# A change to a kernel

A Trainium2 kernel in raw Bass. Each change is traced through the code before it is run; then its result is given, and at the end why.

## The inputs

The reference program's inputs, by name, type and shape:

~~~text
x: float32 [3327, 512]
adj: int32 [3327, 3327]
L0_gnn_w_self: float32 [512, 512]
L0_gnn_w_neigh: float32 [512, 512]
L1_gnn_W: float32 [512, 512]
L1_gnn_a: float32 [256, 1]
L2_gnn_W_lin: float32 [512, 512]
L2_gnn_attn_w: float32 [128]
L3_gnn_W_self: float32 [512, 512]
L3_gnn_b_self: float32 [512]
L3_gnn_W_nb: float32 [512, 512]
L3_gnn_b_nb: float32 [512]
L3_gnn_W_comb: float32 [1024, 512]
L3_gnn_b_comb: float32 [512]
~~~

## The kernel

This version passes the check below. Parts that the changes do not touch are left out, as marked.

~~~python
import concourse.bass as bass
from concourse import mybir
from contextlib import ExitStack
P = 128
N, D = 3327, 512
T = (N + P - 1) // P
NP = T * P
TAIL = N - (T - 1) * P
SPLIT = 120
K = D // P
HALF = NP // 2
CT = 4
CW = CT * P
# ... lines 14 to 20 stand in the diff
BF16 = mybir.dt.bfloat16
# ... lines 22 to 27 stand in the diff
class Chain:
    def __init__(self, eng, sem, per_step=0, step=0):
        self.eng, self.sem, self.at, self.per, self.n = eng, sem, step * per_step, per_step, 0
    def __call__(self, ins):
        self.n += 1
        ins.then_inc(self.sem, 1)
        self.eng.wait_ge(self.sem, self.at + self.n)
    def done(self):
        assert self.n == self.per, (self.n, self.per)
def warm(t):
    return t >= 2
def in_pairs(n, body):
    for t in range(n):
        body(t, t % 2)
def in_fours(n, body):
    for s in range(n):
        body(s, s % 4)
# ... lines 45 to 50 stand in the diff
    def __init__(self, nc, ctx, x, adj, w):
        def sb(name, shape, dt=F32):
            return ctx.enter_context(nc.sbuf_tensor("l0_" + name, shape, dt, side="right"))
        def sem(name):
            return ctx.enter_context(nc.semaphore("l0_" + name))
        self.x, self.adj, self.w = x, adj, w
        self.rows = [sb(f"rows{i}", [P, HALF], I32) for i in range(2)]
        self.x0row = sb("x0row", [P, NP])
        self.w0 = sb("w0", [P, K, D])
        self.w1 = sb("w1", [P, K, D])
        self.avec = sb("avec", [P, D // 2])
        self.nrow = sb("nrow", [P, D])
        self.xin = [sb(f"xin{i}", [P, D]) for i in range(2)]
        self.consts_in, self.x0_in = sem("consts_in"), sem("x0_in")
        self.folds_stored = sem("folds_stored")
        self.rows_in = [sem(f"rows_in{i}") for i in range(2)]
        self.x_in = [sem(f"x_in{i}") for i in range(2)]
    def load(self, sp):
# ... lines 69 to 76 stand in the diff
def weights_block(nc, w, scr, ident, ones, first, done_with):
    with ExitStack() as ctx:
        def sb(name, shape, dt=F32):
            return ctx.enter_context(nc.sbuf_tensor("w_" + name, shape, dt))
        def sem(name):
            done_with.append(nc.alloc_semaphore("w_" + name))
            return done_with[-1]
# ... lines 84 to 100 left out
        loaded, consts, matrix_done, bank_read, chain = (
            sem("loaded"), sem("consts"), sem("matrix_done"), sem("bank_read"), sem("chain"))
# ... lines 103 to 111 left out
        def _(sp):
            def rows(ap):
                return ap.rearrange("(k p) c -> p k c", p=P)
            w_comb = rows(w["L3_gnn_W_comb"])
            for i, n in enumerate(folded):
                sp.dma_start(src[n][:], rows(w[n])).then_inc(mat_in[n], 16)
                sp.dma_start(comb[:, i * K:(i + 1) * K, :], w_comb[:, i * K:(i + 1) * K, :]).then_inc(comb_in[i], 16)
            for n in turned:
                sp.dma_start(src[n][:], rows(w[n])).then_inc(mat_in[n], 16)
            sp.dma_start(wneigh[:], rows(w["L0_gnn_w_neigh"])).then_inc(loaded, 16)
# ... lines 122 to 134 left out
        def _(act):
            tail = (T - 1) * P
            x0_in = w["x"][0:tail, 0:1].rearrange("(t p) a -> p (t a)", p=P)
            with nc.allow_non_contiguous_dma("the first column of x, a row of it to a partition"):
                act.dma_start(x0col[:, 0:T - 1], x0_in).then_inc(x0col_in, 16)
                act.wait_ge(x0col_zero, 1)
                for lo, hi in ((0, SPLIT), (SPLIT, TAIL)):
                    act.dma_start(x0col[lo:hi, T - 1:T], w["x"][tail + lo:tail + hi, 0:1]).then_inc(x0col_in, 16)
            for c in range(NCH):
                w0 = chunk_tiles(c) * P
                act.wait_ge(x0_done, c + 1)
                nc.scalar.copy(first.x0row[:, c * CW:c * CW + w0], px0[c % 2][:, 0:w0]).then_inc(first.x0_in, 1)
        @block.gpsimd
        def _(pool):
# ... lines 149 to 152 left out
            nc.gpsimd.memset(ones[:], 1.0).then_inc(consts, 1)
# ... lines 154 to 212 left out
        def _(dve):
            link = Chain(dve, chain)
# ... lines 215 to 223 left out
            link(nc.vector.reduce_sum(nsum[:], wneigh[:], AX.X))
            for k in range(K):
                last = nc.vector.tensor_scalar(ndiag[:, k, :], ident[:], nsum[:, k:k + 1], None, ALU.mult)
            last.then_inc(diag_ready, 1)
            dve.wait_ge(matrix_done, m + 1)
            nc.vector.tensor_tensor(bias[:], ps[m % 2][:], bcomb[:], ALU.add).then_inc(bank_read, 1)
# ... lines 230 to 232 left out
def layer0_block(nc, x, adj, first, scr, ident, adjT, h, scores, degree, hmean, ones):
    H, d = 4, 128
    with ExitStack() as ctx:
        def sb(name, shape, dt=F32):
            return ctx.enter_context(nc.sbuf_tensor("l0_" + name, shape, dt))
        def pb(name, shape, dt=F32):
            return ctx.enter_context(nc.psum_tensor("l0_" + name, shape, dt))
        def sem(name):
            return ctx.enter_context(nc.semaphore("l0_" + name))
# ... lines 242 to 256 stand in the diff
        mv = sb("mv", [P, 2])
# ... lines 258 to 338 stand in the diff
                if exists(j - 1):
                    late(j - 1, 1 - b)
            skewed(body)
            for b in range(2):
                pool.wait_ge(x1_stored[b], 16 * (T // 2))
# ... lines 344 to 360 stand in the diff
                    pe.wait_ge(xT_ready, t)
                for k in range(K):
                    last = nc.tensor.transpose(p_x[:, k * P:(k + 1) * P], xin[b][:, k * P:(k + 1) * P], ident[:])
                last.then_inc(px_done, 1)
            def project0(t):
                pe.wait_ge(xT_ready, t + 1)
                if not (t == 0):
                    pe.wait_ge(y_read, t)
                for k in range(K):
                    last = nc.tensor.matmul(p_y[:], xT[:, k, :], w0[:, k, :], start=(k == 0), stop=(k == K - 1))
                last.then_inc(y_done, 1)
            def transpose1(t, b):
                pe.wait_ge(x1_ready, t + 1)
                if not (t == 0):
                    pe.wait_ge(x1T_ready, t)
                for k in range(K):
                    last = nc.tensor.transpose(p_x1[:, k * P:(k + 1) * P], x1[b][:, k * P:(k + 1) * P], ident[:])
                last.then_inc(px1_done, 1)
            def project1(t):
                pe.wait_ge(x1T_ready, t + 1)
                if not (t == 0):
                    pe.wait_ge(h_ready, t)
                for k in range(K):
# ... lines 384 to 427 stand in the diff
                    act.wait_ge(y_done, t)
                nc.scalar.copy(xT[:].rearrange("p k c -> p (k c)"), p_x[:]).then_inc(xT_ready, 1)
            def turned1(t):
# ... lines 431 to 437 stand in the diff
            def projected(t):
# ... lines 439 to 446 stand in the diff
                if exists(j - 1):
                    turned1(j - 1)
# ... lines 449 to 456 stand in the diff
                    root(j)
# ... lines 458 to 468 stand in the diff
                if hf == 0 and warm(t):
                    dve.wait_ge(s_ready, t - 1)
# ... lines 471 to 484 stand in the diff
                    nc.vector.memset(rows[hf][96:P, :], 0).then_inc(last_pad, 1)
            def head_scores(t):
                dve.wait_ge(h_ready, t + 1)
                for k in range(2 * H):
                    last = nc.vector.scalar_tensor_tensor(
                        out=prod[:, k * d:(k + 1) * d], in0=h[:, t, k % H, 0:d], scalar=1.0,
                        in1=avec[:, k // H * d:(k // H + 1) * d], op0=ALU.mult, op1=ALU.mult,
                        accum_out=scores[:, bass.ds(t, 1), k])
                last.then_inc(score_done, 1)
                dve.wait_ge(score_done, t + 1)
            def norm(t, b):
                first = t == 0
                link = Chain(dve, chain, 2, t)
                res = x1[b]
                if warm(t):
# ... lines 500 to 502 left out
                nc.vector.scalar_tensor_tensor(out=s[:], in0=degree[:, bass.ds(t, 1)], scalar=1.0, in1=s1[b][:],
                                               op0=ALU.min, op1=ALU.mult).then_inc(s_guarded, 1)
                dve.wait_ge(s_guarded, t + 1)
# ... lines 506 to 508 left out
                nc.vector.scalar_tensor_tensor(out=res[:], in0=nrow[:], scalar=s[:], in1=p_y[:],
                                               op0=ALU.mult, op1=ALU.add).then_inc(y_read, 1)
                dve.wait_ge(y_read, t + 1)
                nc.vector.scalar_tensor_tensor(out=res[:], in0=res[:], scalar=0.0, in1=xin[b][:],
                                               op0=ALU.max, op1=ALU.add).then_inc(res_done, 1)
# ... lines 514 to 516 left out
                link(nc.vector.bn_aggr(mv[:], st[:]))
                nc.vector.tensor_scalar(ve[:], mv[:, 1:2], EPS, None, ALU.add).then_inc(var_ready, 1)
                link.done()
            def scale(t, b):
                res = x1[b]
                dve.wait_ge(std_ready, t + 1)
                nc.vector.reciprocal(rstd[:], sd[:]).then_inc(rstd_ready, 1)
                dve.wait_ge(rstd_ready, t + 1)
                nc.vector.tensor_scalar(x1[b][:], res[:], mv[:, 0:1], rstd[:], ALU.subtract,
                                        ALU.mult).then_inc(x1_ready, 1)
            def body(j, b):
                if exists(j + 2):
                    sums(j + 2, b, 0)
                if exists(j - 2):
                    head_scores(j - 2)
                if exists(j):
                    norm(j, b)
                if exists(j + 2):
                    sums(j + 2, b, 1)
                if exists(j):
# ... lines 537 to 542 stand in the diff
    def __init__(self, nc, ctx, tag, H, x_old, x_new, rho_rows, ident, h, scores, extra, mean):
        self.nc, self.ctx, self.tag, self.H, self.d = nc, ctx, tag, H, D // H
        self.ident, self.h, self.scores, self.extra, self.mean = ident, h, scores, extra, mean
        self.rho_rows = rho_rows
        self.x_in_t = x_old.rearrange("(t p) c -> t p c", p=P)
        self.x_out_t = x_new.rearrange("(t p) c -> t p c", p=P)
        self.parts = [(i, min(P, H * T - i)) for i in range(0, H * T, P)]
        sb, sem = self.sb, self.sem
# ... lines 551 to 553 left out
        self.xin = [sb(f"xin{i}", [P, D]) for i in range(2)]
# ... lines 555 to 559 left out
        (self.smax_ready, self.smax_all_ready, self.args_ready, self.exps_ready, self.rhoT_done,
         self.rhoT_out, self.rho_stored, self.hB_ready, self.chain, self.const_ready) = (
            sem(n) for n in ("smax_ready", "smax_all_ready", "args_ready", "exps_ready", "rhoT_done",
                             "rhoT_out", "rho_stored", "hB_ready", "chain", "const_ready"))
        self.hB0_ready = sem("hB0_ready")
        self.x_in = [sem(f"x_in{i}") for i in range(2)]
# ... lines 566 to 570 left out
    def sb(self, name, shape, dt=F32):
        return self.ctx.enter_context(self.nc.sbuf_tensor(self.tag + name, shape, dt))
    def sem(self, name):
        return self.ctx.enter_context(self.nc.semaphore(self.tag + name))
    def vector_factors(self, dve):
        nc, H, scores = self.nc, self.H, self.scores
        link = Chain(dve, self.chain)
# ... lines 578 to 581 left out
        nc.vector.reduce_max(self.smax[:], sj.rearrange("p t h -> p h t"), AX.X).then_inc(self.smax_ready, 1)
# ... lines 583 to 594 left out
    def tensor_rho(self, pe, bank):
        pe.wait_ge(self.exps_ready, 3)
        flat = self.rho[:].rearrange("p h t -> p (h t)")
        for i, (r0, n) in enumerate(self.parts):
            self.nc.tensor.transpose(bank[0:n, i * P:(i + 1) * P], flat[:, r0:r0 + n],
                                     self.ident[:]).then_inc(self.rhoT_done, 1)
# ... lines 601 to 613 left out
    def pool_top(self, pool):
        pool.wait_ge(self.smax_ready, 1)
        self.nc.gpsimd.partition_all_reduce(self.smax_all[:], self.smax[:], P,
                                            bass.bass_isa.ReduceOp.max).then_inc(self.smax_all_ready, 1)
        pool.wait_ge(self.const_ready, 1)
    def vector_scale(self, dve):
        h = self.h
        self.nc.vector.tensor_tensor(h[:, :, 0, :], h[:, :, 0, :], self.Bj[:, :, 0:1].to_broadcast([P, T, self.d + 1]),
                                     ALU.mult).then_inc(self.hB0_ready, 1)
# ... lines 623 to 665 left out
    def scalar_tile(self, act, n, i=0):
# ... lines 667 to 669 left out
        link = Chain(act, self.act_chain, 4, n)
# ... lines 671 to 696 left out
class Projection2:
    STORED = AT1[-2]
    def __init__(self, nc, ctx, layer1, free_bank, attn_w, w2t, ident, h, scores):
        self.nc, self.layer1, self.ident, self.h, self.scores = nc, layer1, ident, h, scores
        self.H, self.d, self.attn_w, self.w2t, self.x_t = 8, 64, attn_w, w2t, layer1.x_out_t
        def sb(name, shape):
            return ctx.enter_context(nc.sbuf_tensor("p2_" + name, shape, F32))
        def pb(name):
            return ctx.enter_context(nc.psum_tensor("p2_" + name, [P, D], F32))
        def sem(name):
            return ctx.enter_context(nc.semaphore("p2_" + name))
        self.w2, self.avec, self.prod = sb("w2", [P, K, D]), sb("avec", [P, 2 * self.d]), sb("prod", [P, 2 * D])
        self.xin = [sb(f"xin{i}", [P, D]) for i in range(2)]
        self.xT = [sb(f"xT{i}", [P, K, P]) for i in range(2)]
        self.p_x, self.p_h = [free_bank, pb("px1")], [pb("ph0"), pb("ph1")]
        self.consts_in, self.px_done, self.xT_ready, self.h_done, self.h_ready, self.prod_ready, self.score_done = (
            sem(n) for n in ("consts_in", "px_done", "xT_ready", "h_done", "h_ready", "prod_ready", "score_done"))
        self.x_in = [sem(f"x_in{i}") for i in range(2)]
# ... lines 715 to 731 left out
    def tensor(self, pe):
        nc, p_x, p_h, xin, xT = self.nc, self.p_x, self.p_h, self.xin, self.xT
# ... lines 734 to 754 left out
    def vector(self, dve):
        nc, H, d, h, prod = self.nc, self.H, self.d, self.h, self.prod
        nc.vector.memset(h[:, :, :, d:d + 1], 1.0)
        def head_scores(t):
            dve.wait_ge(self.h_ready, t + 1)
            for k in range(2):
                nc.vector.tensor_tensor(prod[:, k * D:(k + 1) * D].rearrange("p (h d) -> p h d", d=d), h[:, t, :, 0:d],
                                        self.avec[:, k * d:(k + 1) * d].unsqueeze(1).to_broadcast([P, H, d]),
                                        ALU.mult).then_inc(self.prod_ready, 1)
            dve.wait_ge(self.prod_ready, 2 * t + 2)
            nc.vector.reduce_sum(self.scores[:, t, 0:2 * H], prod[:].rearrange("p (h d) -> p h d", d=d),
                                 AX.X).then_inc(self.score_done, 1)
            dve.wait_ge(self.score_done, t + 1)
        def copy_h(t, b):
            dve.wait_ge(self.h_done, t + 1)
            nc.vector.tensor_copy(h[:, t, :, 0:d],
                                  self.p_h[b][:].rearrange("p (h d) -> p h d", d=d)).then_inc(self.h_ready, 1)
# ... lines 772 to 785 left out
def attention1_block(nc, scr, ident, adjT, h, h_next, scores, empty, hmean, attn_w):
# ... lines 787 to 789 left out
    with ExitStack() as ctx:
        A = Attention(nc, ctx, "a1_", H, scr["x1"], scr["x2"], scr["rho"], ident, h, scores, empty, hmean)
# ... lines 792 to 798 left out
        w_ready, w_free, att_ready = A.sem("w_ready"), A.sem("w_free"), A.sem("att_ready")
# ... lines 800 to 802 left out
        def _(sp):
            A.sync_rho(sp)
            def chunk(c):
                w = SIZE1[c]
                for head in range(H):
                    if c > 0 or head >= 2:
                        sp.wait_ge(w_ready, T * (H * c + head - 1))
# ... lines 810 to 819 left out
        def _(dve):
# ... lines 821 to 824 left out
            for c in range(NCH):
                w, i0 = SIZE1[c] * P, AT1[c] * P
                for head in range(H):
                    dve.wait_ge(rho_in[head % 2], 32 * c + 16 * (head // 2) + 16)
                    for j in range(T):
                        n = T * (H * c + head) + j
# ... lines 831 to 837 stand in the diff
        def _(pe):
            A.tensor_rho(pe, p_rho)
            for c in range(NCH):
                for head in range(H):
                    bank = acc[head % 2]
                    for j in range(T):
# ... lines 844 to 850 left out
                        pe.wait_ge(w_ready, n + 1)
                        for m, (i0, cnt) in enumerate(banks):
                            for i in range(i0, min(i0 + cnt, SIZE1[c])):
                                last = nc.tensor.matmul(
                                    bank[m][:, (i - i0) * (d + 1):(i - i0 + 1) * (d + 1)],
                                    wgt[n % W][:, i * P:(i + 1) * P], h[:, j, head, :],
                                    start=(j == 0 and i == i0), stop=(j == T - 1), skip_group_check=True)
# ... lines 858 to 885 left out
class Factors2:
    def __init__(self, nc, ctx, H, ident, scores, rho_rows):
        self.nc, self.H, self.ident, self.scores, self.rho_rows = nc, H, ident, scores, rho_rows
        self.parts = [(i, min(P, H * T - i)) for i in range(0, H * T, P)]
        def sb(name, shape):
            return ctx.enter_context(nc.sbuf_tensor("f2_" + name, shape, F32))
        def sem(name):
            return ctx.enter_context(nc.semaphore("f2_" + name))
        self.Bj, self.qj, self.rho = sb("Bj", [P, T, H]), sb("qj", [P, T, H]), sb("rho", [P, H, T])
        self.smax, self.smax_all = sb("smax", [P, H]), sb("smax_all", [P, H])
        self.rows = sb("rows", [P, len(self.parts) * P])
# ... lines 897 to 900 left out
    def vector(self, dve, bank):
        nc, H, scores = self.nc, self.H, self.scores
        sj, si = scores[:, :, H:2 * H], scores[:, :, 0:H]
        nc.vector.reduce_max(self.smax[:], sj.rearrange("p t h -> p h t"), AX.X).then_inc(self.smax_ready, 1)
        dve.wait_ge(self.smax_all_ready, 1)
        top = self.smax_all[:].unsqueeze(1).to_broadcast([P, T, H])
        nc.vector.tensor_tensor(si, si, top, ALU.add).then_inc(self.chain, 1)
        nc.vector.tensor_tensor(sj, sj, top, ALU.subtract).then_inc(self.chain, 1)
        dve.wait_ge(self.chain, 2)
        nc.vector.tensor_scalar(si, si, 1.0 - SLOPE, 60.0, ALU.mult, ALU.min).then_inc(self.args_ready, 1)
# ... lines 911 to 916 left out
    def tensor(self, pe, bank):
        pe.wait_ge(self.exps_ready, 1)
        flat = self.rho[:].rearrange("p h t -> p (h t)")
        for i, (r0, n) in enumerate(self.parts):
            self.nc.tensor.transpose(bank[0:n, i * P:(i + 1) * P], flat[:, r0:r0 + n],
                                     self.ident[:]).then_inc(self.rhoT_done, 1)
# ... lines 923 to 938 left out
def attention2_block(nc, scr, ident, adjT, h, scores, padrow):
    H, d = 8, 64
    HT = T // 2
    FD = HT * P
# ... lines 943 to 946 left out
    with ExitStack() as ctx:
        def sb(name, shape, dt=F32):
            return ctx.enter_context(nc.sbuf_tensor("a2_" + name, shape, dt))
        def sem(name):
            return ctx.enter_context(nc.semaphore("a2_" + name))
# ... lines 952 to 968 left out
        (const_ready, hB0_ready, hB_ready, w_ready, w_used, acc_read, turned_ready, turned_read, link,
         normed_ready, normed_out) = (
            sem(n) for n in ("const_ready", "hB0_ready", "hB_ready", "w_ready", "w_used", "acc_read",
                             "turned_ready", "turned_read", "link", "normed_ready", "normed_out"))
        (r_ready, var_ready, rstd_ready, tile_done, act_link) = (
            sem(n) for n in ("r_ready", "var_ready", "rstd_ready", "tile_done", "act_link"))
        (tail_normed, x_in, tail_link, tail_var, tail_rstd, tail_done, x_out) = (
            sem(n) for n in ("tail_normed", "x_in", "tail_link", "tail_var", "tail_rstd", "tail_done", "x_out"))
# ... lines 977 to 985 left out
        def _(sp):
            F.sync(sp)
            by_head = scr["rho"].rearrange("(h t) p -> h (t p)", h=H)
            for u in range(U):
                half, head = u // H, u % H
                if u >= 2:
                    sp.wait_ge(w_ready, T * (u - 1))
# ... lines 993 to 1001 left out
                if u >= H + 2:
                    sp.dma_start(h[:, HT:T, u - H - 2, 0:d], x2_p[:, HT:T, (u - H - 2) * d:(u - H - 1) * d]).then_inc(x_in, 16)
            for head in (H - 2, H - 1):
                sp.wait_ge(w_used, T * (H + head + 1))
                sp.dma_start(h[:, HT:T, head, 0:d], x2_p[:, HT:T, head * d:(head + 1) * d]).then_inc(x_in, 16)
# ... lines 1007 to 1013 left out
        def _(dve):
# ... lines 1015 to 1017 left out
            nc.vector.tensor_tensor(h[:, :, 0, :], h[:, :, 0, :], F.Bj[:, :, 0:1].to_broadcast([P, T, d + 1]),
                                    ALU.mult).then_inc(hB0_ready, 1)
            def turn(u, k):
# ... lines 1021 to 1026 left out
                if k == 2:
                    half = u // H
                    dve.wait_ge(acc_read, 3 * u + 3)
                    nc.vector.tensor_tensor(rden[:], turned[:, 2, :, 0], padrow[:, half * HT:(half + 1) * HT],
                                            ALU.add).then_inc(link, 1)
                    dve.wait_ge(link, u + 1)
                    nc.vector.reciprocal(rden[:], rden[:]).then_inc(turned_ready, 1)
            for u in range(U):
                half, head = u // H, u % H
                dve.wait_ge(rho_in[u % 2], 16 * (u // 2) + 16)
                for j in range(T):
                    n = T * u + j
                    if n >= W:
# ... lines 1040 to 1046 stand in the diff
                        if j == 12 + 6 * (k % 2):
                            dve.wait_ge(ln_in[k % 2], 32 * (k // 2) + 32)
                            nc.vector.tensor_tensor(xx[k % 2][:], xx[k % 2][:], xa[k % 2][:], ALU.add).then_inc(r_ready, 1)
            for k in range(3):
                turn(U - 1, k)
            dve.wait_ge(x_in, 16 * H)
            for k in range(HT):
                dve.wait_ge(tail_normed, k + 1)
                row = xr[:, k, :]
                nc.vector.tensor_tensor(row.rearrange("p (h d) -> p h d", d=d), h[:, k, :, 0:d], h[:, HT + k, :, 0:d],
                                        ALU.add).then_inc(tail_link, 1)
# ... lines 1058 to 1062 left out
                nc.vector.tensor_scalar(var_b[:, k:k + 1], mv[:, k, 1:2], EPS, None, ALU.add)
                nc.vector.tensor_scalar(nm_b[:, k:k + 1], mv[:, k, 0:1], -1.0, None, ALU.mult).then_inc(tail_var, 1)
        @block.tensor
        def _(pe):
            F.tensor(pe, bank)
            for u in range(U):
                head = u % H
                for j in range(T):
# ... lines 1071 to 1078 left out
                    pe.wait_ge(w_ready, n + 1)
# ... lines 1080 to 1089 left out
        def _(pool):
            F.pool(pool)
            pool.wait_ge(const_ready, 1)
            for k in range(HT):
                pool.wait_ge(var_ready, k + 1)
                nc.gpsimd.tensor_tensor(rstd[:], var[:], mhalf[:], ALU.pow).then_inc(rstd_ready, 1)
# ... lines 1096 to 1099 left out
        def _(act):
# ... lines 1101 to 1108 left out
            def normalise(u):
                half, head = u // H, u % H
# ... lines 1111 to 1124 left out
            def norm(k):
                x = xx[k % 2]
                act.wait_ge(r_ready, k + 1)
                nc.scalar.activation(xa[k % 2][:], x[:], ACT.Copy, accum_out=sm[:]).then_inc(act_link, 1)
# ... lines 1129 to 1152 left out
def layer3_block(nc, out, scr, ident, adjT, degree):
    with ExitStack() as ctx:
        def sem(name):
            return ctx.enter_context(nc.semaphore("l3_" + name))
        x_t = scr["x3"].rearrange("(t p) c -> t p c", p=P)
# ... lines 1158 to 1161 left out
        x_in, z_out, xT_out, xT_in = ([sem(f"{n}{i}") for i in range(2)]
# ... lines 1163 to 1166 left out
        with ExitStack() as c1:
            def sb1(name, shape):
                return c1.enter_context(nc.sbuf_tensor("l3_" + name, shape, F32))
            def pb1(name):
                return [c1.enter_context(nc.psum_tensor(f"l3_{name}{i}", [P, D], F32)) for i in range(2)]
            xin, zt = [sb1(f"xin{i}", [P, D]) for i in range(2)], [sb1(f"zt{i}", [P, D]) for i in range(2)]
# ... lines 1173 to 1229 left out
            def _(act):
                def turned(t, b):
# ... lines 1232 to 1235 left out
                    nc.scalar.copy(xT[b][:].rearrange("p k c -> p (k c)"), p_x[b][:]).then_inc(xT_ready, 1)
                in_pairs(T, turned)
            @block.vector
            def _(dve):
                dve.wait_ge(consts_in, 32)
                def add_bias(t, b):
# ... lines 1242 to 1244 left out
                    nc.vector.tensor_tensor(zt[b][:], p_z[b][:], bias[:], ALU.add).then_inc(z_ready, 1)
                in_pairs(T, add_bias)
        parts = ctx.enter_context(nc.sbuf_tensor("l3_parts", [P, T, 2, D], F32R))
        with c2:
            p_y = [c2.enter_context(nc.psum_tensor(f"l3_py{i}", [P, D], F32)) for i in range(2)]
# ... lines 1250 to 1269 left out
            def _(act):
# ... lines 1271 to 1273 left out
                def high(t, b):
                    act.wait_ge(ymm_done, t + 1)
                    nc.scalar.copy(parts[:, t, 0, :], p_y[b][:]).then_inc(hi_ready, 1)
                in_pairs(T, high)
            @block.vector
            def _(dve):
                def low(t, b):
                    dve.wait_ge(hi_ready, t + 1)
                    nc.vector.tensor_tensor(parts[:, t, 1, :], p_y[b][:], parts[:, t, 0, :].bitcast(F32),
                                            ALU.subtract).then_inc(lo_ready, 1)
                in_pairs(T, low)
        def sb(name, shape, dt=F32):
            return ctx.enter_context(nc.sbuf_tensor("l3_" + name, shape, dt))
        C = 4
        cols = [sb(f"cols{i}", [P, CW], F32R) for i in range(C)]
        xin = [sb(f"xres{i}", [P, D]) for i in range(2)]
        zin = [sb(f"zres{i}", [P, D]) for i in range(2)]
# ... lines 1291 to 1293 left out
        spacer = sb("spacer", [P, 1])
        acc = [[ctx.enter_context(nc.psum_tensor(f"l3_acc{s}_{i}", [P, D], F32)) for i in range(CT)]
               for s in range(2)]
        cols_ready, cols_free, sum_done, chain, acc_read, var_ready, rstd_ready, o_ready, chain0, res_ready = (
            sem("cols_ready"), sem("cols_free"), sem("sum_done"), sem("chain"), sem("acc_read"),
            sem("var_ready"), sem("rstd_ready"), sem("o_ready"), sem("chain0"), sem("res_ready"))
# ... lines 1300 to 1307 stand in the diff
            def load(t, b):
                if warm(t):
                    sp.wait_ge(o_out[b], 8 * (t - b))
                sp.dma_start(xin[b][:], x_t[t]).then_inc(in_[b], 16)
                sp.dma_start(zin[b][:], z_t[t]).then_inc(in_[b], 16)
            def store(t, b):
# ... lines 1314 to 1322 stand in the diff
                load(t, b)
            in_pairs(T, body)
            store(T - 2, 0)
            store(T - 1, 1)
            sp.wait_ge(o_out[0], 16 * (T // 2))
            sp.wait_ge(o_out[1], 16 * (T // 2) + 16)
        @block.scalar
        def _(act):
            act.sem_inc(cols_free, C)
            def group(g, gb):
                w = chunk_tiles(g) * P
                def convert(j, b):
# ... lines 1335 to 1341 stand in the diff
        @block.tensor
        def _(pe):
            def group(g, gb):
                def step(j, b):
                    b = (b + T * gb) % C
                    first, end = j == 0, j == T - 1
                    if first and warm(g):
                        pe.wait_ge(acc_read, CT * (g - 1))
                    pe.wait_ge(cols_ready, T * g + j + 1)
                    for i in range(chunk_tiles(g)):
                        for k in range(2):
                            last = nc.tensor.matmul(acc[gb][i][:], cols[b][:, i * P:(i + 1) * P],
                                                    parts[:, bass.ds(j, 1), k, :].rearrange("p a c -> p (a c)"),
# ... lines 1355 to 1358 left out
                pe.sem_inc(sum_done, 1)
            in_pairs(NCH, group)
        @block.gpsimd
        def _(pool):
            nc.gpsimd.memset(mhalf[:], -0.5).then_inc(const_ready, 1)
            pool.wait_ge(const_ready, 1)
            def root(t, b):
                pool.wait_ge(var_ready, t + 1)
                nc.gpsimd.tensor_tensor(rstd[:], ve[:], mhalf[:], ALU.pow).then_inc(rstd_ready, 1)
            in_pairs(T, root)
        @block.vector
        def _(dve):
# ... lines 1371 to 1373 left out
            def group(g, gb):
                dve.wait_ge(sum_done, g + 1)
                for i in range(chunk_tiles(g)):
                    tile(CT * g + i, i % 2, acc[gb][i])
            def tile(t, b, sums):
                link = Chain(dve, chain, 2, t)
                dve.wait_ge(in_[b], 16 * (t - b) + 32)
                nc.vector.scalar_tensor_tensor(out=zin[b][:], in0=sums[:], scalar=rdeg[:, bass.ds(t, 1)], in1=zin[b][:],
                                               op0=ALU.mult, op1=ALU.add).then_inc(acc_read, 1)
                dve.wait_ge(acc_read, t + 1)
                nc.vector.scalar_tensor_tensor(out=xin[b][:], in0=zin[b][:], scalar=0.0, in1=xin[b][:],
                                               op0=ALU.max, op1=ALU.add).then_inc(res_ready, 1)
# ... lines 1386 to 1389 left out
                nc.vector.tensor_scalar(ve[:], mv[:, 1:2], EPS, None, ALU.add).then_inc(var_ready, 1)
                dve.wait_ge(rstd_ready, t + 1)
                nc.vector.tensor_scalar(zin[b][:], xin[b][:], mv[:, 0:1], rstd[:], ALU.subtract,
                                        ALU.mult).then_inc(o_ready, 1)
# ... lines 1394 to 1396 left out
def build(nc, w, out):
    x, adj = w["x"], w["adj"]
    def dram(name, shape):
        return nc.dram_tensor(name, shape, F32, kind="Internal").ap()
    scr = {"w2t": dram("w2t", [P, K, D]), "fold": dram("fold", [2, P, K, D]),
           "bias": dram("bias_all", [P, D]),
           "x1": dram("x1", [NP, D]), "x2": dram("x2", [NP, D]),
           "x3": dram("x3", [NP, D]), "att": dram("att", [NP, D]), "z": dram("z", [NP, D]), "x3T": dram("x3T", [T, P, K, P]),
           "rho": dram("rho", [8 * T, P])}
    with ExitStack() as ctx:
        def sb(name, shape, dt=F32):
            return ctx.enter_context(nc.sbuf_tensor(name, shape, dt))
        ident = sb("ident", [P, P])
        ones = sb("ones", [P, P])
        inputs0 = ExitStack()
        first = Layer0Inputs(nc, inputs0, x, adj, w)
        done_with = []
        zeroed = nc.alloc_semaphore("pad_zeroed")
        weights_block(nc, w, scr, ident, ones, first, done_with)
# ... lines 1416 to 1422 stand in the diff
            h1 = hbuf[:, 0:T * (D + 4)].rearrange("p (t h d) -> p t h d", t=T, h=4)
            h2 = hbuf[:].rearrange("p (t h d) -> p t h d", t=T, h=8)
            hmean = c2.enter_context(nc.sbuf_tensor("hmean", [P, D], F32))
            layer0_block(nc, x, adj, first, scr, ident, adjT, h1, scores, degree, hmean, ones)
            inputs0.close()
            nc.clear_and_free_semaphores(done_with)
            pad_block(nc, zeroed, padrow, empty, degree, ident)
            attention1_block(nc, scr, ident, adjT, h1, h2, scores, empty, hmean, w["L2_gnn_attn_w"])
            attention2_block(nc, scr, ident, adjT, h2, scores, padrow)
        layer3_block(nc, out, scr, ident, adjT, degree)
def pad_block(nc, zeroed, padrow, empty, degree, ident):
    with ExitStack() as ctx:
        block = ctx.enter_context(nc.Block())
        @block.vector
        def _(dve):
# ... lines 1438 to 1440 left out
            nc.vector.tensor_copy(padrow[:, T - 1:T], ident[:, P - 1:P])
_INS = ['x', 'adj', 'L0_gnn_w_self', 'L0_gnn_w_neigh', 'L1_gnn_W', 'L1_gnn_a', 'L2_gnn_W_lin', 'L2_gnn_attn_w',
# ... lines 1443 to 1458 left out
~~~

## The check

Each version is built for the chip and then run in the instruction-level simulator with its race detector on. The run must end, and the outputs must be finite and agree with the reference within bounds. A version can fail by a data race, a semaphore race, a deadlock, NaN or inf, wrong values, a read of memory that it has not written, or a refusal by the build. The simulator fills memory that was never written with NaN and refuses most reads of bytes that still belong to an earlier tile. The race detector takes semaphore waits and drains, with what follows from them, as order. Queue order serves between TensorE's matmuls and transposes, except in the row-tile case below; on another engine it does not order a compute instruction's write after an earlier compute instruction's read, whatever the distance. It also counts as data races, when nothing orders them, two engines on one PSUM bank and 32-partition quadrant, reads included; two matmuls from different row tiles of one tiling mode into one bank and quadrant; and two Pool instructions in which different Q7 cores both read or both write the same 16 partitions, the cores being counted from each operand's start partition. A wait on an engine's compute instruction covers its earlier compute instructions. Most reads of SBUF or PSUM bytes last written under another tensor's name are refused, padding included.

## Change 1, to the kernel above

~~~diff
--- before.py
+++ after.py
@@ -14,7 +14,6 @@
 NCH = (T + CT - 1) // CT
 SIZE1 = [4, 4, 4, 4, 4, 3, 3]
 AT1 = [sum(SIZE1[:c]) for c in range(len(SIZE1))]
-CH = [(0, 7), (7, 6), (13, 7), (20, 6)]
 SLOPE = 0.2
 EPS = 1e-5
 F32 = mybir.dt.float32
@@ -22,6 +21,7 @@
 F32R = mybir.dt.float32r
 I32 = mybir.dt.int32
 U8 = mybir.dt.uint8
+U16 = mybir.dt.uint16
 ALU = mybir.AluOpType
 ACT = mybir.ActivationFunctionType
 AX = mybir.AxisListType
@@ -45,6 +45,9 @@
 def skewed(body):
     for j in range(-2, T + 1):
         body(j, j % 2)
+def nodes(a, t, lo=0, hi=P):
+    n0 = 2 * P * (t // 2) + t % 2
+    return a[n0 + 2 * lo:min(n0 + 2 * hi - 1, N):2]
 def exists(t):
     return 0 <= t < T
 class Layer0Inputs:
@@ -69,8 +72,8 @@
         for hf in range(2):
             width = HALF if hf == 0 else N - HALF
             sp.dma_start(self.rows[hf][:, 0:width],
-                         self.adj[0:P, hf * HALF:hf * HALF + width]).then_inc(self.rows_in[hf], 16)
-        sp.dma_start(self.xin[0][:], self.x[0:P, :]).then_inc(self.x_in[0], 16)
+                         nodes(self.adj, 0)[:, hf * HALF:hf * HALF + width]).then_inc(self.rows_in[hf], 16)
+        sp.dma_start(self.xin[0][:], nodes(self.x, 0)).then_inc(self.x_in[0], 16)
         sp.dma_start(self.w1[:], self.w["L1_gnn_W"].rearrange("(k p) c -> p k c", p=P)).then_inc(self.consts_in, 16)
         sp.dma_start(self.avec[:], self.w["L1_gnn_a"].rearrange("a b -> (a b)").partition_broadcast(P)
                      ).then_inc(self.consts_in, 16)
@@ -242,15 +245,14 @@
         rows, x0row, w0, w1, avec, nrow, xin = (
             first.rows, first.x0row, first.w0, first.w1, first.avec, first.nrow, first.xin)
         consts_in, x0_in, rows_in, x_in = first.consts_in, first.x0_in, first.rows_in, first.x_in
-        rows_bf = [sb(f"rows_bf{i}", [P, HALF], BF16) for i in range(2)]
-        identb = sb("identb", [P, P], BF16)
+        rows8 = [sb(f"rows8_{i}", [P, NP], U8) for i in range(2)]
         xT = sb("xT", [P, K, P])
         x1 = [sb(f"x1{i}", [P, D]) for i in range(2)]
         x1T = sb("x1T", [P, K, P])
-        hsum = hmean
-        s4 = [sb(f"s4_{i}", [P, 4]) for i in range(2)]
+        xs, xsum = sb("xs", [P, K, T]), sb("xsum", [P, K])
+        s2 = [sb(f"s2_{i}", [P, 2]) for i in range(2)]
         deg2 = [sb(f"deg2_{i}", [P, 2]) for i in range(2)]
-        s2, s1 = sb("s2", [P, 2]), [sb(f"s1_{i}", [P, 1]) for i in range(2)]
+        s1 = [sb(f"s1_{i}", [P, 1]) for i in range(2)]
         s = sb("s_i", [P, 1])
         st = sb("st", [P, 6])
         spacer = sb("spacer", [P, 1])
@@ -258,81 +260,70 @@
         ve = sb("ve", [P, 1])
         sd = sb("sd", [P, 1])
         rstd = sb("rstd", [P, 1])
-        tp = [pb(f"tp{i}", [P, 1024], BF16) for i in range(2)]
         p_x, p_y, p_x1, p_h = pb("px", [P, D]), pb("py", [P, D]), pb("px1", [P, D]), pb("ph", [P, D])
-        prod = pb("prod", [P, 2 * D])
+        prod = pb("prod", [P, 4 * D])
         sum_done, score_done = sem("sum_done"), sem("score_done")
         pads_zero, last_pad = sem("pads_zero"), sem("last_pad")
-        ident_ready, chain = sem("ident_ready"), sem("chain")
-        conv_done, tp_done, cols_ready = sem("conv_done"), sem("tp_done"), sem("cols_ready")
+        chain = sem("chain")
+        conv_done, cols_in = sem("conv_done"), sem("cols_in")
         px_done, xT_ready, y_done = sem("px_done"), sem("xT_ready"), sem("y_done")
         s_ready, y_read, res_done, var_ready, std_ready, x1_ready = (
             sem("s_ready"), sem("y_read"), sem("res_done"), sem("var_ready"), sem("std_ready"), sem("x1_ready"))
-        deg_chain, s_guarded = sem("deg_chain"), sem("s_guarded")
+        s_guarded = sem("s_guarded")
         px1_done, x1T_ready, h_done, h_ready = sem("px1_done"), sem("x1T_ready"), sem("h_done"), sem("h_ready")
         rows_free = [sem(f"rows_free{i}") for i in range(2)]
         x1_stored = [sem(f"x1_stored{i}") for i in range(2)]
-        hsum_done, hmean_done, rstd_ready = sem("hsum_done"), sem("hmean_done"), sem("rstd_ready")
-        adj_t = adj[0:(T - 1) * P, :].rearrange("(t p) c -> t p c", p=P)
-        x_t = x[0:(T - 1) * P, :].rearrange("(t p) c -> t p c", p=P)
+        xsum_ready, hmean_done, rstd_ready = sem("xsum_ready"), sem("hmean_done"), sem("rstd_ready")
+        ones_set = sem("ones_set")
         x1_t = scr["x1"].rearrange("(t p) c -> t p c", p=P)
-        tail = (T - 1) * P
+        cols16 = adjT[:].rearrange("p b i two -> p b (i two)").bitcast(U16)
         block = ctx.enter_context(nc.Block())
         @block.sync
         def _(sp):
             def body(t, b):
-                edge = t == T - 1
                 if t == 0:
                     return
                 for hf in range(2):
-                    if hf == 1 and not (t < 2):
+                    if hf == 1 and t >= 2:
                         features(t - 1, 1 - b)
                     width = HALF if hf == 0 else N - HALF
                     at = slice(hf * HALF, hf * HALF + width)
                     sp.wait_ge(rows_free[hf], 2 * t)
-                    if edge:
+                    if t == T - 1:
                         sp.wait_ge(last_pad, hf + 1)
                         for lo, hi in ((0, SPLIT), (SPLIT, TAIL)):
                             sp.dma_start(rows[hf][lo:hi, 0:width],
-                                         adj[tail + lo:tail + hi, at]).then_inc(rows_in[hf], 16)
+                                         nodes(adj, t, lo, hi)[:, at]).then_inc(rows_in[hf], 16)
                     else:
-                        sp.dma_start(rows[hf][:, 0:width], adj_t[t, :, at]).then_inc(rows_in[hf], 16)
+                        sp.dma_start(rows[hf][:, 0:width], nodes(adj, t)[:, at]).then_inc(rows_in[hf], 16)
             def features(t, b):
                 if warm(t):
                     sp.wait_ge(res_done, t - 1)
                 if t == T - 1:
                     sp.wait_ge(last_pad, 3)
                     for lo, hi in ((0, SPLIT), (SPLIT, TAIL)):
-                        sp.dma_start(xin[b][lo:hi, :], x[tail + lo:tail + hi, :]).then_inc(x_in[b], 16)
+                        sp.dma_start(xin[b][lo:hi, :], nodes(x, t, lo, hi)).then_inc(x_in[b], 16)
                 else:
-                    sp.dma_start(xin[b][:], x_t[t]).then_inc(x_in[b], 16)
+                    sp.dma_start(xin[b][:], nodes(x, t)).then_inc(x_in[b], 16)
             in_pairs(T, body)
             features(T - 1, 1)
         @block.gpsimd
         def _(pool):
             nc.gpsimd.memset(rows[1][:, HALF - 1:HALF], 0).then_inc(pads_zero, 1)
             pool.wait_ge(first.folds_stored, 4 * 16)
-            nc.gpsimd.memset(h[:, :, :, d:d + 1], 1.0)
-            nc.gpsimd.memset(hsum[:], 0.0).then_inc(hsum_done, 1)
+            nc.gpsimd.memset(h[:, :, :, d:d + 1], 1.0).then_inc(ones_set, 1)
             def late(t, b):
                 pool.wait_ge(x1_ready, t + 1)
                 pool.dma_start(x1_t[t], x1[b][:]).then_inc(x1_stored[b], 16)
-                pool.wait_ge(h_ready, t + 1)
-                pool.wait_ge(hsum_done, t + 1)
-                nc.gpsimd.tensor_tensor(hsum[:].rearrange("p (h d) -> p h d", d=d), h[:, t, :, 0:d],
-                                        hsum[:].rearrange("p (h d) -> p h d", d=d), ALU.add).then_inc(hsum_done, 1)
             def degrees(t, b):
-                link = Chain(pool, deg_chain, 1, t)
-                pool.wait_ge(sum_done, 4 * t + 4)
-                link(nc.gpsimd.tensor_tensor(s2[:], s4[b][:, 0:2], s4[b][:, 2:4], ALU.add))
+                pool.wait_ge(sum_done, 2 * t + 2)
                 if warm(t):
                     pool.wait_ge(y_read, t - 1)
-                nc.gpsimd.tensor_tensor(s1[b][:], s2[:, 0:1], s2[:, 1:2], ALU.add)
+                nc.gpsimd.tensor_tensor(s1[b][:], s2[b][:, 0:1], s2[b][:, 1:2], ALU.add)
                 pool.wait_ge(conv_done, 2 * t + 2)
                 nc.gpsimd.tensor_tensor(degree[:, bass.ds(t, 1)], deg2[b][:, 0:1], deg2[b][:, 1:2],
                                         ALU.add).then_inc(s_ready, 1)
                 pool.wait_ge(s_ready, t + 1)
-                link.done()
             def body(j, b):
                 if exists(j + 1):
                     degrees(j + 1, 1 - b)
@@ -344,17 +335,6 @@
         @block.tensor
         def _(pe):
             pe.wait_ge(consts_in, 32)
-            pe.wait_ge(ident_ready, 1)
-            def columns(t, hf):
-                pe.wait_ge(conv_done, 2 * t + hf + 1)
-                for c in (2 * hf, 2 * hf + 1):
-                    if c >= 2 or not (t == 0):
-                        pe.wait_ge(cols_ready, 4 * t + c - 1)
-                    for i in range(CH[c][1]):
-                        o = (CH[c][0] + i) * P - hf * HALF
-                        last = nc.tensor.transpose(tp[c % 2][:, i * P:(i + 1) * P],
-                                                   rows_bf[hf][:, o:o + P], identb[:])
-                    last.then_inc(tp_done, 1)
             def transpose0(t, b):
                 pe.wait_ge(x_in[b], 8 * (t - b) + 16 + (16 if t == T - 1 else 0))
                 if not (t == 0):
@@ -384,44 +364,40 @@
                     last = nc.tensor.matmul(p_h[:], x1T[:, k, :], w1[:, k, :], start=(k == 0), stop=(k == K - 1))
                 last.then_inc(h_done, 1)
             def body(j, b):
-                if exists(j + 1):
-                    columns(j + 1, 0)
                 if exists(j):
                     project0(j)
                 if exists(j - 1):
                     transpose1(j - 1, 1 - b)
                 if exists(j + 1):
-                    columns(j + 1, 1)
                     transpose0(j + 1, 1 - b)
                 if exists(j - 1):
                     project1(j - 1)
             skewed(body)
-            pe.wait_ge(hsum_done, T + 1)
-            nc.tensor.matmul(p_y[:], ones[:], hsum[:], start=True, stop=True).then_inc(hmean_done, 1)
+            pe.wait_ge(xsum_ready, 1)
+            for k in range(K):
+                last = nc.tensor.matmul(p_y[:], xsum[:, k:k + 1].to_broadcast([P, P]), w1[:, k, :],
+                                        start=(k == 0), stop=(k == K - 1))
+            last.then_inc(hmean_done, 1)
         @block.scalar
         def _(act):
             def convert(t, b, hf):
                 edge = 16 if t == T - 1 else 0
                 act.wait_ge(rows_in[hf], 16 * t + 16 + edge)
-                if not (t == 0):
-                    act.wait_ge(tp_done, 4 * (t - 1) + 2 * (hf + 1))
-                elif hf == 0:
+                if warm(t):
+                    act.wait_ge(cols_in, 16 * (t - 1))
+                elif t == 0 and hf == 0:
                     act.wait_ge(pads_zero, 1)
                 if hf == 0 and warm(t):
                     act.wait_ge(s_ready, t - 1)
-                nc.scalar.activation(rows_bf[hf][:], rows[hf][:], ACT.Copy,
+                nc.scalar.activation(rows8[b][:, hf * HALF:(hf + 1) * HALF], rows[hf][:], ACT.Copy,
                                      accum_out=deg2[b][:, hf:hf + 1]).then_inc(conv_done, 1)
             def release(t, hf):
                 act.wait_ge(conv_done, 2 * t + hf + 1)
                 act.sem_inc(rows_free[hf], 1)
-            def columns(t, hf):
-                if t == 0 and hf == 0:
+            def columns(t, b):
+                if t == 0:
                     act.wait_ge(first.folds_stored, 4 * 16)
-                for c in (2 * hf, 2 * hf + 1):
-                    act.wait_ge(tp_done, 4 * t + c + 1)
-                    j0, n = CH[c]
-                    nc.scalar.copy(adjT[:, j0:j0 + n, bass.ds(t * P, P)],
-                                   tp[c % 2][:, 0:n * P].rearrange("p (n c) -> p n c", c=P)).then_inc(cols_ready, 1)
+                act.dma_start_transpose(cols16[:, :, t * P:(t + 1) * P], rows8[b][:].bitcast(U16)).then_inc(cols_in, 16)
             def turned0(t):
                 act.wait_ge(px_done, t + 1)
                 if not (t == 0):
@@ -431,7 +407,10 @@
                 act.wait_ge(px1_done, t + 1)
                 if not (t == 0):
                     act.wait_ge(h_done, t)
-                nc.scalar.copy(x1T[:].rearrange("p k c -> p (k c)"), p_x1[:]).then_inc(x1T_ready, 1)
+                for k in range(K):
+                    last = nc.scalar.activation(x1T[:, k, :], p_x1[:, k * P:(k + 1) * P], ACT.Copy,
+                                                accum_out=xs[:, k, t:t + 1])
+                last.then_inc(x1T_ready, 1)
             def root(t):
                 act.wait_ge(var_ready, t + 1)
                 nc.scalar.activation(sd[:], ve[:], ACT.Sqrt).then_inc(std_ready, 1)
@@ -439,8 +418,6 @@
                 act.wait_ge(h_done, t + 1)
                 nc.scalar.copy(h[:, t, :, 0:d], p_h[:].rearrange("p (h d) -> p h d", d=d)).then_inc(h_ready, 1)
             def body(j, b):
-                if exists(j + 1):
-                    columns(j + 1, 0)
                 if exists(j + 2):
                     convert(j + 2, b, 0)
                     release(j + 2, 0)
@@ -449,8 +426,7 @@
                 if exists(j + 2):
                     convert(j + 2, b, 1)
                     release(j + 2, 1)
-                if exists(j + 1):
-                    columns(j + 1, 1)
+                    columns(j + 2, b)
                 if exists(j + 1):
                     turned0(j + 1)
                 if exists(j):
@@ -458,11 +434,11 @@
                 if exists(j - 1):
                     projected(j - 1)
             skewed(body)
+            act.wait_ge(cols_in, 16 * T)
             act.wait_ge(hmean_done, 1)
             nc.scalar.mul(hmean[:], p_y[:], 1.0 / N)
         @block.vector
         def _(dve):
-            nc.vector.tensor_copy(identb[:], ident[:]).then_inc(ident_ready, 1)
             def sums(t, b, hf):
                 edge = 16 if t == T - 1 else 0
                 dve.wait_ge(rows_in[hf], 16 * t + 16 + edge)
@@ -471,14 +447,12 @@
                 if t == 0:
                     dve.wait_ge(pads_zero, 1)
                     dve.wait_ge(x0_in, NCH)
-                for k in range(2):
-                    if k == 1:
-                        dve.wait_ge(sum_done, 4 * t + 2 * hf + 1)
-                    nc.vector.scalar_tensor_tensor(
-                        out=prod[:, 0:HALF // 2], in0=rows[hf][:, k * HALF // 2:(k + 1) * HALF // 2], scalar=1.0,
-                        in1=x0row[:, (2 * hf + k) * HALF // 2:(2 * hf + k + 1) * HALF // 2],
-                        op0=ALU.mult, op1=ALU.mult, accum_out=s4[b][:, 2 * hf + k:2 * hf + k + 1]).then_inc(sum_done, 1)
-                dve.wait_ge(sum_done, 4 * t + 2 * hf + 2)
+                if t > 0 or hf > 0:
+                    dve.wait_ge(sum_done, 2 * t + hf)
+                nc.vector.scalar_tensor_tensor(
+                    out=prod[:, 0:HALF], in0=rows[hf][:], scalar=1.0, in1=x0row[:, hf * HALF:(hf + 1) * HALF],
+                    op0=ALU.mult, op1=ALU.mult, accum_out=s2[b][:, hf:hf + 1]).then_inc(sum_done, 1)
+                dve.wait_ge(sum_done, 2 * t + hf + 1)
                 dve.sem_inc(rows_free[hf], 1)
                 if t == T - 2:
                     dve.wait_ge(conv_done, 2 * t + hf + 1)
@@ -537,6 +511,9 @@
                     scale(j, b)
                 if j == T - 3:
                     nc.vector.memset(xin[1][96:P, :], 0.0).then_inc(last_pad, 1)
+                if j == T - 1:
+                    dve.wait_ge(x1T_ready, T)
+                    nc.vector.reduce_sum(xsum[:], xs[:], AX.X).then_inc(xsum_ready, 1)
             skewed(body)
             head_scores(T - 1)
 class Attention:
@@ -831,7 +808,7 @@
                         dve.wait_ge(w_free, n + 1)
                         nc.vector.scalar_tensor_tensor(
                             out=wgt[n % W][:, 0:w], in0=rho_b[head % 2][:, 0:w], scalar=A.qj[:, j, head:head + 1],
-                            in1=adjT[:, j, i0:i0 + w], op0=ALU.max, op1=ALU.mult).then_inc(w_ready, 1)
+                            in1=adjT[:, j // 2, i0:i0 + w, j % 2], op0=ALU.max, op1=ALU.mult).then_inc(w_ready, 1)
             dve.wait_ge(w_free, W + T * H * NCH)
             P2.vector(dve)
         @block.tensor
@@ -1040,7 +1017,7 @@
                         dve.wait_ge(w_used, n - W + 1)
                     nc.vector.scalar_tensor_tensor(
                         out=wgt[:, n % W, :], in0=rho_b[u % 2][:], scalar=F.qj[:, j, head:head + 1],
-                        in1=adjT[:, j, half * FD:(half + 1) * FD], op0=ALU.max, op1=ALU.mult).then_inc(w_ready, 1)
+                        in1=adjT[:, j // 2, half * FD:(half + 1) * FD, j % 2], op0=ALU.max, op1=ALU.mult).then_inc(w_ready, 1)
                     if u >= 1 and j in (4, 6, 8):
                         turn(u - 1, (j - 4) // 2)
                     for k in first_half_tiles(u):
@@ -1300,8 +1277,6 @@
         const_ready = sem("const_ready")
         in_ = [sem(f"in{i}") for i in range(2)]
         o_out = [sem(f"o_out{i}") for i in range(2)]
-        out_t = out[0:(T - 1) * P, :].rearrange("(t p) c -> t p c", p=P)
-        tail = (T - 1) * P
         block = ctx.enter_context(nc.Block())
         @block.sync
         def _(sp):
@@ -1314,9 +1289,9 @@
                 sp.wait_ge(o_ready, t + 1)
                 if t == T - 1:
                     for lo, hi in ((0, SPLIT), (SPLIT, TAIL)):
-                        sp.dma_start(out[tail + lo:tail + hi, :], zin[b][lo:hi, :]).then_inc(o_out[b], 16)
+                        sp.dma_start(nodes(out, t, lo, hi), zin[b][lo:hi, :]).then_inc(o_out[b], 16)
                 else:
-                    sp.dma_start(out_t[t], zin[b][:]).then_inc(o_out[b], 16)
+                    sp.dma_start(nodes(out, t), zin[b][:]).then_inc(o_out[b], 16)
             def body(t, b):
                 if warm(t):
                     store(t - 2, b)
@@ -1335,7 +1310,7 @@
                     b = (b + T * gb) % C
                     act.wait_ge(cols_free, T * g + j + 1)
                     nc.scalar.copy(cols[b][:, 0:w],
-                                   adjT[:, bass.ds(j, 1), bass.ds(CW * g, w)].rearrange("p a c -> p (a c)")
+                                   adjT[:, j // 2, CW * g:CW * g + w, j % 2]
                                    ).then_inc(cols_ready, 1)
                 in_fours(T, convert)
             in_pairs(NCH, group)
@@ -1416,7 +1391,7 @@
         degree = sb("degree", [P, T])
         padrow = sb("padrow", [P, T])
         empty = sb("empty", [P, T])
-        adjT = sb("adjT", [P, T, NP], U8)
+        adjT = sb("adjT", [P, T // 2, NP, 2], U8)
         with ExitStack() as c2:
             hbuf = c2.enter_context(nc.sbuf_tensor("hbuf", [P, T * (D + 8)], F32))
             scores = c2.enter_context(nc.sbuf_tensor("scores", [P, T, 16], F32))
~~~

### Trace

1. Hunks, in order.
 - `CH` goes; `U16` and `nodes` come.
 - First loads of `rows` and `xin[0]` go through `nodes`.
 - `rows_bf`, `identb`, `tp`, `s4`, `hsum` go; `rows8`, `xs`, `xsum`, `s2[2]`, a 4*D `prod`, `cols_in`, `xsum_ready`, `ones_set` and the view `cols16` come.
 - Sync loads are renumbered; Pool loses the running sum of h and one add.
 - TensorE loses `columns`; the mean becomes four matmuls from `xsum` into `p_y`.
 - ScalarE converts to `rows8`, issues a DMA transpose per tile, and `turned1` accumulates into `xs`.
 - VectorE makes one product per half and a late `reduce_sum`.
 - Readers of `adjT` index `j // 2` and `j % 2`; output rows go through `nodes`; `adjT` becomes `[P, T // 2, NP, 2]`.

2. Node order. T = 26, NP = 3328, TAIL = 127, HALF = 1664. `nodes(a, 0)` is rows 0, 2, .., 254. `nodes(a, 24)` starts at 3072 and stops before 3327: 128 rows. For t = 25 the start is 3073: part (0,120) is 3073..3311, 120 rows; part (120,127) is 3313..3325, 7 rows. Partition 127 of tile 25 would be node 3327, which is the pad, as before. The counts fit the destination slices.

3. Does the transpose give the same numbering to the contraction side? `rows8[b]` as U16 is [128, 1664]; word 128*b2+p holds columns 256*b2+2p and the next. `cols16` is [128, 13, 3328], and its slice at `t*P` is [128, 13, 128]. So `adjT[p, b2, i, two]` is the edge from the output node at position i of the new order to node 256*b2+2p+two, which is `nodes` for tile 2*b2+two. Readers take `j // 2` and `j % 2`. `x0row` stays in natural column order, and so do the `rows` columns it multiplies. The pad column is still column 3327, zeroed by `rows[1][:, HALF - 1:HALF]`. Values and indices agree.

4. Is the transpose legal? The Trainium skill, under DMA: Bandwidth & Descriptors, asks for an HWDGE issuer, an SBUF destination, 2-byte elements, and a partition count in multiples of 16. ACT, `adjT`, U16 and 128 meet these. Its warning concerns transposing streams on different queues; the printed lines issue all of these from ACT, so they form one stream.

5. PSUM. `prod` is 4*512*4 = 8 KiB, four banks; `px`, `py`, `px1`, `ph` take four. Eight in total, equal to 2+4+2 before. The product writes 1664 fp32 into `prod`, and only VectorE touches those banks. SBUF: `rows8` equals `rows_bf` at 6656 bytes, `adjT` keeps 86528, and `xs` plus `xsum` add 432 against 256 for `identb`. Growth is small.

6. Degree chain. Sums for tile t raise `sum_done` to 2t+1 and 2t+2; Pool waits for 2t+2 before reading both columns of `s2[b]`. Could sums(t+2) overwrite `s2[b]` early? Its first half waits for `s_ready` at t+1, raised by the Pool add after the `s1` add, and a wait on a compute instruction covers earlier compute instructions of that engine. The product is self-ordered by `sum_done` 2t+hf. This closes.

7. Mean. `turned1` writes `xs[:, k, t]` for k = 0..3 and the last increments `x1T_ready`; VectorE waits for 26 before reducing. Can that wait hang? In its body 25 it follows `scale(25)`, so `x1_ready` is already 26; TensorE's `transpose1(25)` and ScalarE's `turned1(25)` then need nothing later from VectorE. The last matmuls wait for `xsum_ready`, which follows norm(25), the last reader of `p_y`. `xsum[:, k:k+1]` broadcast as stationary gives the same sum on all 128 partitions. The pad row of x1 comes from zero inputs, so it adds zero.

8. `ones_set` has no waiter in the printed lines. The h columns it guards are disjoint from `0:d`, and `s_ready` increments of later Pool instructions are awaited, so the memset is covered.

9. `rows8` producer to transpose. `release(t, 0)` and `release(t, 1)` wait for `conv_done` 2t+1 and 2t+2 on ACT before `columns(t, b)` issues. The source is complete. Before the first transpose ACT waits `folds_stored` 64, which guards the space of `adjT`.

10. Can a conversion overwrite `rows8[b]` while the transpose two tiles earlier still reads it? The guard is `if warm(t): act.wait_ge(cols_in, 16 * (t - 1))`. By hand:
 - t = 0: convert, transpose 0 issued, no wait on `cols_in`.
 - t = 1: not warm, so no wait on `cols_in`; transpose 1 issued while transpose 0 may be in flight. Both add 16 to the same `cols_in`.
 - t = 2: wait for 16, meaning transpose 0 is done. But 16 is also reached by transpose 1 alone, or by part of each.
 - t = 10: transposes 0..7 were awaited at t = 9 (128); 8 and 9 are both outstanding; the wait is for 144, which either can supply.
 - t = 25: the wait is for 384 with transposes 23 and 24 outstanding.

11. Does something else order the two? Both are on the ACT queue. The same DMA page says completion is not FIFO per issuing engine, and that two DMAs in flight sharing a semaphore can satisfy a wait before the older one has landed; it advises one semaphore per in-flight slot. No wait between transpose t-2 and the issue of transpose t-1 names the former: the wait in convert(t-1) is 16*(t-2), covering only up to t-3. The other two-buffer streams here split theirs by parity: `x_in[b]`, `x1_stored[b]`, `o_out[b]`. `cols_in` is one name for both slots. So the wait at t = 2 can be met by different increments, and the rewrite of `rows8[0]` would then overlap a live read. The final `16 * T` wait needs every increment and is sound.

12. Weighing. The ambiguous `cols_in` wait is structural: two increments are unordered on every schedule from t = 2, in the first trips of the loop. A data race on `rows8` is only its consequence. No hang, wrong value or refusal was traced; the remaining doubt is whether transposes on one queue are taken as finishing in order. The forecast is a semaphore race at the wait for `cols_in` in `convert`.

Verdict before the run: it fails with a semaphore race (chance of passing: 21 in 100).

### Result

The version failed with a semaphore race.

~~~text
SemaphoreRace: Activation (I-1380) waits for semaphore $132 l0_cols_in >= 16, which can be met by Activation (I-1366) (incremented it to 16) and also by Activation (I-1375) (incremented it to 32): on hardware the wait may pass after either.
~~~

## Trying a fix

Steps 10 and 11 found this. The message's wait for `l0_cols_in` >= 16 is the one in `convert` at t = 2; I-1366 is transpose 0 and I-1375 transpose 1, whose increments to 16 and 32 are unordered. Each buffer of `rows8` needs its own semaphore.

~~~diff
--- before.py
+++ after.py
@@ -266,5 +266,5 @@
         pads_zero, last_pad = sem("pads_zero"), sem("last_pad")
         chain = sem("chain")
-        conv_done, cols_in = sem("conv_done"), sem("cols_in")
+        conv_done, cols_in = sem("conv_done"), [sem(f"cols_in{i}") for i in range(2)]
         px_done, xT_ready, y_done = sem("px_done"), sem("xT_ready"), sem("y_done")
         s_ready, y_read, res_done, var_ready, std_ready, x1_ready = (
@@ -385,5 +385,5 @@
                 act.wait_ge(rows_in[hf], 16 * t + 16 + edge)
                 if warm(t):
-                    act.wait_ge(cols_in, 16 * (t - 1))
+                    act.wait_ge(cols_in[b], 8 * (t - b))
                 elif t == 0 and hf == 0:
                     act.wait_ge(pads_zero, 1)
@@ -398,5 +398,5 @@
                 if t == 0:
                     act.wait_ge(first.folds_stored, 4 * 16)
-                act.dma_start_transpose(cols16[:, :, t * P:(t + 1) * P], rows8[b][:].bitcast(U16)).then_inc(cols_in, 16)
+                act.dma_start_transpose(cols16[:, :, t * P:(t + 1) * P], rows8[b][:].bitcast(U16)).then_inc(cols_in[b], 16)
             def turned0(t):
                 act.wait_ge(px_done, t + 1)
@@ -435,5 +435,6 @@
                     projected(j - 1)
             skewed(body)
-            act.wait_ge(cols_in, 16 * T)
+            for b in range(2):
+                act.wait_ge(cols_in[b], 16 * (T // 2))
             act.wait_ge(hmean_done, 1)
             nc.scalar.mul(hmean[:], p_y[:], 1.0 / N)
~~~

Before conversion t, slot b has had t // 2 transposes, so 8 * (t - b) counts them all: 16 at t = 2 and 3, 192 at t = 24 and 25. The next increment of that slot is issued after the wait. The final waits need 208 on each. One more semaphore is small against those removed. The remaining risk is a later fault that the first hid, in the transpose's layout or the broadcast stationary operand. Chance of passing: 83 in 100.

The patched version passed the check.

The run confirms that a semaphore per slot removes the reported race and that the remaining hunks pass together; no run tested them one by one, and the patched version was not run on a chip. The patch cures the fault: each counted wait now stands for one buffer. It gives up no part of the change, and transposes of neighbouring tiles may still overlap. The printed lines show no other place to mend.

## Why change 1 failed

The message reports that transpose 0 or transpose 1 can meet the wait. The rule behind it is on the Trainium skill's page DMA: Bandwidth & Descriptors: a DMA's engines finish independently, so two DMAs in flight on one semaphore can fill each other's count.

Before the change `rows_bf` was read by TensorE, and the wait was on `tp_done`, raised by transposes that complete in program order. That count could be met in one way only.

On a chip the same page reports stale data on trn2 from a shared semaphore; here `rows8[b]` could be overwritten mid-read (not run).

The trace in hindsight. The forecast was right. Steps 10 and 11 decided it: the counts 16, 144 and 384 against two outstanding transposes, and the missing wait between tile t-2's transpose and the issue of tile t-1's. The doubt left in step 12, whether transposes on one queue are taken as finishing in order, is settled for the check: they are not. The patched version keeps the other changes, so the check also accepts the node order, the PSUM layout and the mean of steps 2 to 8. Step 9's remark that `folds_stored` "guards the space of `adjT`" rests on left-out lines.

To carry over. When DMAs share a semaphore, find at each wait the increments that it does not count. Each must be ordered after the wait or after the increments that the wait counts; otherwise a count meant for an older DMA may be met by a newer one. A wait that counts every DMA issued so far, with the next issued after it, is sound.
